# A change to a kernel

A Trainium2 kernel in Tile for eight cores. Each change is traced through the code before it is run; then its result is given, and at the end why.

## The inputs

From the reference program:

~~~python
kernel_name = 'mk_adj_resnorm_d1_adj_512_d124f0'
_drawn_inputs = setup_float32
def setup_float32(seed: int = 0):
    np.random.seed(seed)
    _w = jnp.asarray
    def _rec_inputs():
        import jax
        import jax.numpy as jnp
        _gk = jax.random.key(0)
        x = -0.0005963 + 1.001 * jax.random.normal(jax.random.fold_in(_gk, 1), (3327, 512), jnp.float32)
        _w = (1.0 + jnp.arange(3327, dtype=jnp.float32)) ** -0.5
        _w = _w / _w.mean()
        _pij = jnp.clip(0.00480914 * _w[:, None] * _w[None, :], 0.0, 1.0)
        _a = jax.random.uniform(jax.random.fold_in(_gk, 2), (3327, 3327)) < _pij
        _af = _a.astype(jnp.float32)
        adj = _af
        return x, adj
    x, adj = _rec_inputs()
    def _L0_gnn_setup():
        import jax, jax.numpy as jnp
        import numpy as np
        N = 6144
        D_IN = 512
        D_OUT = 512
        DENSITY = 0.005
        key = jax.random.key(0)
        ks = jax.random.split(key, 12)
        x = jax.random.normal(ks[0], (N, D_IN), dtype=jnp.float32)
        adj_a = (jax.random.uniform(ks[1], (N, N)) < DENSITY).astype(jnp.float32)
        adj_b = (jax.random.uniform(ks[2], (N, N)) < DENSITY).astype(jnp.float32)
        W_sa = jax.random.normal(ks[3], (D_IN, D_OUT), dtype=jnp.float32) * (1.414 / np.sqrt(D_IN + D_OUT))
        a_sa = jax.random.normal(ks[4], (1, 2 * D_OUT), dtype=jnp.float32) * (1.414 / np.sqrt(1 + 2 * D_OUT))
        stdv = 1.0 / np.sqrt(D_OUT)
        W_gcnb = jax.random.uniform(ks[5], (D_IN, D_OUT), minval=-stdv, maxval=stdv, dtype=jnp.float32)
        b_gcnb = jax.random.uniform(ks[6], (D_OUT,), minval=-stdv, maxval=stdv, dtype=jnp.float32)
        s = 1.0 / np.sqrt(2 * D_IN)
        Wa = jax.random.uniform(ks[7], (1, 2 * D_IN), minval=-s, maxval=s, dtype=jnp.float32)
        ba = jax.random.uniform(ks[8], (1,), minval=-s, maxval=s, dtype=jnp.float32)
        Wb = jax.random.uniform(ks[9], (1, 2 * D_IN), minval=-s, maxval=s, dtype=jnp.float32)
        bb = jax.random.uniform(ks[10], (1,), minval=-s, maxval=s, dtype=jnp.float32)
        return {'x': x, 'adj_a': adj_a, 'adj_b': adj_b, 'W_sa': W_sa, 'a_sa': a_sa, 'W_gcnb': W_gcnb, 'b_gcnb': b_gcnb, 'Wa': Wa, 'ba': ba, 'Wb': Wb, 'bb': bb}
    _L0_gnn_all = _L0_gnn_setup()
    _L0_gnn_in = {k: v for k, v in _L0_gnn_all.items() if k in ('W_sa', 'a_sa', 'W_gcnb', 'b_gcnb', 'Wa', 'ba', 'Wb', 'bb', )}
    del _L0_gnn_all
    return {
        "x": x,
        "adj": adj,
        "L0_gnn_W_sa": _L0_gnn_in["W_sa"],
        "L0_gnn_a_sa": _L0_gnn_in["a_sa"],
        "L0_gnn_W_gcnb": _L0_gnn_in["W_gcnb"],
        "L0_gnn_b_gcnb": _L0_gnn_in["b_gcnb"],
        "L0_gnn_Wa": _L0_gnn_in["Wa"],
        "L0_gnn_ba": _L0_gnn_in["ba"],
        "L0_gnn_Wb": _L0_gnn_in["Wb"],
        "L0_gnn_bb": _L0_gnn_in["bb"],
    }
def setup_float32(seed=0):
    import zlib
    import numpy as np
    out = dict(_drawn_inputs(seed))
    spreads = {}
    factors = {'L0_gnn_a_sa': 3.283, 'L0_gnn_b_gcnb': 21.63, 'L0_gnn_Wa': 3.196}
    for name, (base, spread) in spreads.items():
        noise = np.random.default_rng([zlib.crc32(name.encode()), seed]).standard_normal(out[name].shape)
        drawn = base * np.exp(spread * noise) if base else spread * noise
        out[name] = jnp.asarray(drawn.astype(out[name].dtype))
    for name, factor in factors.items():
        out[name] = (out[name] * factor).astype(out[name].dtype)
    return out
def setup_inputs():
    return {k: jnp.asarray(v).astype(jnp.bfloat16) for k, v in setup_float32(0).items()}
~~~

## The kernel

This version passes the check below.

~~~python
from concourse import bass, mybir
from concourse.expressions import smax
N = 3327
D = 512
NB = 26
RI = 416
JG = 832
TILES = [(0, 128), (128, 128), (256, 96), (352, 64)]
XCH = [(0, 4), (4, 8), (8, 14), (14, 20), (20, 26)]
ACH = [(0, 8), (8, 16), (16, 26)]
F32 = mybir.dt.float32
BF = mybir.dt.bfloat16
U16 = mybir.dt.int16
AF = mybir.ActivationFunctionType
OP = mybir.AluOpType
def input_shard_spec():
    return {}
def kernel(tc, ins, outs):
    nc = tc.nc
    x, adj = ins["x"], ins["adj"]
    wsa, asa = ins["L0_gnn_W_sa"], ins["L0_gnn_a_sa"]
    wg, bg = ins["L0_gnn_W_gcnb"], ins["L0_gnn_b_gcnb"]
    Wa, ba, Wb, bb = ins["L0_gnn_Wa"], ins["L0_gnn_ba"], ins["L0_gnn_Wb"], ins["L0_gnn_bb"]
    out = outs[0]
    def jbase(a):
        return JG * a - (1 if a == 3 else 0)
    from contextlib import ExitStack
    with ExitStack() as es:
        big = es.enter_context(tc.sbuf_pool(name="big", bufs=1))
        wk = es.enter_context(tc.sbuf_pool(name="wk", bufs=2))
        sm = es.enter_context(tc.sbuf_pool(name="sm", bufs=1))
        ps_sl = es.enter_context(tc.psum_pool(name="ps_sl", bufs=1))
        ps_misc = es.enter_context(tc.psum_pool(name="ps_misc", bufs=1))
        ps_st = es.enter_context(tc.psum_pool(name="ps_st", bufs=2))
        ps_acc = es.enter_context(tc.psum_pool(name="ps_acc", bufs=1))
        xs = big.tile([128, NB, D], BF, name="xs")
        adjn = big.tile([128, 13, JG], BF, name="adjn")
        at = big.tile([128, NB, RI], BF, name="at")
        mk = big.tile([128, NB, RI], U16, name="mk")
        ex = big.tile([128, NB, RI], BF, name="ex")
        ws = big.tile([128, 4, D], BF, name="ws")
        wgs = big.tile([128, 4, D], BF, name="wgs")
        a_b = sm.tile([128, 2 * D], BF, name="a_b")
        bg_b = sm.tile([128, D], BF, name="bg_b")
        wrow = sm.tile([16, 128], BF, name="wrow")
        gbias = sm.tile([128, 2], BF, name="gbias")
        pid = nc.sync.partition_id()
        st = nc.sync.snap(smax(pid * RI - 1, 0), min_val=0, max_val=7 * RI - 1)
        def load_x(eng, c):
            b0, b1 = XCH[c]
            for a in range(4):
                r0 = jbase(a) + 32 * b0
                eng.dma_start(
                    out=xs[32 * a:32 * a + 32, b0:b1, :],
                    in_=x[r0:r0 + 32 * (b1 - b0), :].rearrange("(b c) d -> c b d", c=32))
        def load_adj(eng, c):
            b0, b1 = ACH[c]
            for a in range(4):
                c0 = jbase(a) + 32 * b0
                eng.dma_start(
                    out=adjn[32 * a:32 * a + 32, :, 32 * b0:32 * b1],
                    in_=adj[bass.ds(st, RI), c0:c0 + 32 * (b1 - b0)].rearrange("(g r) c -> r g c", r=32))
        load_x(nc.scalar, 0)
        load_adj(nc.sync, 0)
        load_x(nc.scalar, 1)
        nc.gpsimd.dma_start(out=a_b[:], in_=asa[0:1, :].partition_broadcast(128))
        nc.gpsimd.dma_start(out=ws[:], in_=wsa[:, :].rearrange("(t p) o -> p t o", p=128))
        load_adj(nc.sync, 1)
        xo = []
        for t, (i0, n) in enumerate(TILES):
            xt = sm.tile([128, D], BF, name=f"xo{t}")
            nc.sync.dma_start(out=xt[:n, :], in_=x[bass.ds(st + i0, n), :])
            xo.append(xt)
        load_x(nc.scalar, 2)
        load_adj(nc.sync, 2)
        load_x(nc.scalar, 3)
        load_x(nc.scalar, 4)
        nc.gpsimd.dma_start(out=wrow[0:8, :], in_=Wa[0, :].rearrange("(t p) -> t p", p=128))
        nc.gpsimd.dma_start(out=wrow[8:16, :], in_=Wb[0, :].rearrange("(t p) -> t p", p=128))
        nc.gpsimd.dma_start(out=gbias[:, 0:1], in_=ba[None, :].partition_broadcast(128))
        nc.gpsimd.dma_start(out=gbias[:, 1:2], in_=bb[None, :].partition_broadcast(128))
        nc.gpsimd.dma_start(out=bg_b[:], in_=bg[None, :].partition_broadcast(128))
        nc.gpsimd.dma_start(out=wgs[:], in_=wg[:, :].rearrange("(t p) o -> p t o", p=128))
        ident_f = sm.tile([128, 128], F32, name="ident_f")
        nc.gpsimd.memset(ident_f[:], 1.0)
        nc.gpsimd.affine_select(out=ident_f[:], in_=ident_f[:], compare_op=OP.is_equal, fill=0.0,
                                base=0, pattern=[[-1, 128]], channel_multiplier=1)
        ident = sm.tile([128, 128], BF, name="ident")
        nc.gpsimd.tensor_copy(ident[:], ident_f[:])
        ones_f = sm.tile([128, 128], F32, name="ones_f")
        nc.gpsimd.memset(ones_f[:], 1.0)
        acc = sm.tile([128, RI], F32, name="acc")
        mhalf = sm.tile([128, 1], F32, name="mhalf")
        nc.gpsimd.memset(mhalf[:], -0.5)
        def transpose_adj(c):
            b0, b1 = ACH[c]
            if c == 0:
                nc.vector.memset(adjn[96:128, :, 0:1], 0.0)
            for b in range(b0, b1, 2):
                nc.vector.transpose(
                    at[:, b:b + 2, :].rearrange("p b (g r) -> p g b r", r=32),
                    adjn[:, :, 32 * b:32 * b + 64].rearrange("p g (b r) -> p g b r", r=32))
        psA = [ps_acc.tile([128, D], F32, name=f"psA{dt}") for dt in range(4)]
        def mm_a(b):
            for dt in range(4):
                nc.tensor.matmul(psA[dt][:, :RI], xs[:, b, 128 * dt:128 * dt + 128], at[:, b, :],
                                 start=(b == 0), stop=(b == NB - 1))
        transpose_adj(0)
        junk = sm.tile([128, D], F32, name="junk")
        v1c = sm.tile([128, 4], F32, name="v1c")
        v2c = sm.tile([128, 4], F32, name="v2c")
        dg = sm.tile([128, 4, 128], F32, name="dg")
        v2b = sm.tile([128, D], F32, name="v2b")
        v1w = sm.tile([128, 4, 2, 128], BF, name="v1w")
        v1lo = sm.tile([128, 4], F32, name="v1lo")
        v1h = sm.tile([128, 4], BF, name="v1h")
        sr = sm.tile([128, NB], F32, name="sr")
        for dt in range(4):
            nc.vector.tensor_tensor_reduce(out=junk[:], in0=ws[:, dt, :], in1=a_b[:, D:2 * D], scale=1.0, scalar=0.0,
                                           op0=OP.mult, op1=OP.add, accum_out=v2c[:, dt:dt + 1])
        for dt in range(4):
            nc.gpsimd.tensor_scalar(dg[:, dt, :], ident_f[:], v2c[:, dt:dt + 1], None, OP.mult)
        pv = ps_misc.tile([128, D], F32, name="pm")
        for dt in range(4):
            nc.tensor.matmul(pv[:, 128 * dt:128 * dt + 128], ones_f[:], dg[:, dt, :], start=True, stop=True)
        nc.scalar.copy(v2b[:], pv[:])
        for dt in range(4):
            nc.vector.tensor_tensor_reduce(out=junk[:], in0=ws[:, dt, :], in1=a_b[:, 0:D], scale=1.0, scalar=0.0,
                                           op0=OP.mult, op1=OP.add, accum_out=v1c[:, dt:dt + 1])
        nc.vector.tensor_copy(v1h[:], v1c[:])
        nc.vector.tensor_tensor(v1lo[:], v1c[:], v1h[:], OP.subtract)
        for dt in range(4):
            nc.gpsimd.tensor_scalar(v1w[:, dt, 0, :], ones_f[:], v1c[:, dt:dt + 1], None, OP.mult)
            nc.gpsimd.tensor_scalar(v1w[:, dt, 1, :], ones_f[:], v1lo[:, dt:dt + 1], None, OP.mult)
        xT = sm.tile([128, 4, RI], BF, name="xT")
        for dt in range(4):
            pt = ps_misc.tile([128, 1024], BF, name="pm")
            for t, (i0, n) in enumerate(TILES):
                nc.tensor.transpose(pt[:, i0:i0 + n], xo[t][:n, 128 * dt:128 * dt + 128], ident[:n, :n])
            nc.scalar.copy(xT[:, dt, :], pt[:, :RI])
        wT = sm.tile([128, 16], BF, name="wT")
        pw = ps_misc.tile([128, 1024], BF, name="pm")
        nc.tensor.transpose(pw[:, :16], wrow[:, :], ident[:16, :16])
        nc.scalar.copy(wT[:], pw[:, :16])
        psl = ps_sl.tile([128, D], F32, name="psl")
        for k in range(8):
            nc.tensor.matmul(psl[:, :RI], v1w[:, k // 2, k % 2, :], xT[:, k // 2, :], start=(k == 0), stop=(k == 7))
        slb = sm.tile([128, RI], F32, name="slb")
        nc.scalar.mul(slb[:], psl[:, :RI], 0.99)
        wx = sm.tile([128, 4, 3], BF, name="wx")
        nc.vector.tensor_copy(wx[:, :, 0], wT[:, 4:8])
        nc.vector.tensor_copy(wx[:, :, 1], wT[:, 12:16])
        nc.vector.tensor_copy(wx[:, :, 2], v1c[:])
        sr01 = sm.tile([128, NB], F32, name="sr01")
        for c in range(1, len(ACH)):
            transpose_adj(c)
        for b in range(NB):
            mm_a(b)
        for b in range(NB):
            nc.vector.tensor_tensor_reduce(out=junk[:], in0=xs[:, b, :], in1=v2b[:], scale=1.0, scalar=0.0,
                                           op0=OP.mult, op1=OP.add, accum_out=sr[:, b:b + 1])
        nc.vector.tensor_scalar(sr01[:], sr[:], 0.01, None, OP.mult)
        def make_e(b0, nb, c0, c1):
            w = c1 - c0
            tmp = wk.tile([128, 2, RI], F32, name="tmp")
            for k in range(nb):
                nc.vector.tensor_scalar(tmp[:, k, :w], slb[:, c0:c1], sr[:, b0 + k:b0 + k + 1], sr01[:, b0 + k:b0 + k + 1], OP.add, OP.max)
            nc.scalar.activation(ex[:, b0:b0 + nb, c0:c1], tmp[:, :nb, :w], AF.Exp, scale=-1.0)
            nc.vector.tensor_scalar(mk[:, b0:b0 + nb, c0:c1], at[:, b0:b0 + nb, c0:c1], 0.0, -1.0, OP.not_equal, OP.mult)
            e16 = ex[:, b0:b0 + nb, c0:c1].bitcast(U16)
            nc.vector.tensor_tensor(e16, e16, mk[:, b0:b0 + nb, c0:c1], OP.bitwise_and)
            for k in range(nb):
                b = b0 + k
                if b == 0:
                    nc.gpsimd.tensor_copy(acc[:, c0:c1], ex[:, b, c0:c1])
                else:
                    nc.gpsimd.tensor_tensor(acc[:, c0:c1], acc[:, c0:c1], ex[:, b, c0:c1], OP.add)
        for b in range(0, NB, 2):
            make_e(b, 2, 0, 128)
        for b in range(0, NB, 2):
            make_e(b, 2, 128, RI)
        y2 = sm.tile([128, 4, RI], BF, name="y2")
        for dt in range(4):
            nc.scalar.copy(y2[:, dt, :], psA[dt][:, :RI])
        half = sm.tile([128, 2], F32, name="half")
        nc.vector.tensor_scalar(half[:], gbias[:], 0.5, None, OP.mult)
        gates, bts, dens = [], [], []
        for t, (i0, n) in enumerate(TILES):
            pb = ps_st.tile([128, D], F32, name="pst")
            for dt in range(4):
                nc.tensor.matmul(pb[:n, :], y2[:, dt, i0:i0 + n], wgs[:, dt, :], start=(dt == 0), stop=(dt == 3))
            pg = ps_misc.tile([128, D], F32, name="pm")
            for dt in range(4):
                nc.tensor.matmul(pg[:n, 0:3], xT[:, dt, i0:i0 + n], wx[:, dt, :], start=(dt == 0), stop=False, skip_group_check=True)
            for dt in range(4):
                nc.tensor.matmul(pg[:n, 0:2], y2[:, dt, i0:i0 + n], wT[:, dt:dt + 9:8], start=False, stop=(dt == 3), skip_group_check=True)
            g = sm.tile([128, 2], F32, name=f"g{t}")
            for q in range(2):
                nc.scalar.activation(g[:n, q:q + 1], pg[:n, q:q + 1], AF.Tanh, bias=half[:n, q:q + 1], scale=0.5)
            nc.vector.tensor_scalar(g[:n, :], g[:n, :], 0.5, 0.5, OP.mult, OP.add)
            bt = sm.tile([128, D], F32, name=f"bt{t}")
            nc.vector.tensor_tensor(bt[:n, :], pb[:n, :], bg_b[:n, :], OP.add)
            nc.gpsimd.tensor_scalar(bt[:n, :], bt[:n, :], g[:n, 1:2], None, OP.mult)
            ep = sm.tile([128, 1], F32, name=f"ep{t}")
            nc.scalar.activation(ep[:n, :], pg[:n, 2:3], AF.Exp, scale=0.01)
            nc.vector.tensor_scalar(ep[:n, :], ep[:n, :], 1e-5, None, OP.mult)
            dens.append(ep)
            gates.append(g)
            bts.append(bt)
        for t, (i0, n) in enumerate(TILES):
            pe = ps_acc.tile([128, 4, n], F32, name=f"psA{t}")
            for b in range(NB):
                for dt in range(4):
                    nc.tensor.matmul(pe[:, dt, :], xs[:, b, 128 * dt:128 * dt + 128], ex[:, b, i0:i0 + n],
                                     start=(b == 0 and dt == 0), stop=(b == NB - 1), skip_group_check=True)
            pd = ps_misc.tile([128, D], F32, name="pm")
            nc.tensor.matmul(pd[:n, 0:1], acc[:, i0:i0 + n], ones_f[:, 0:1], start=True, stop=True)
            sa = sm.tile([128, 1], F32, name=f"sa{t}")
            nc.vector.tensor_tensor(sa[:n, :], pd[:n, 0:1], dens[t][:n, :], OP.add)
            nc.vector.reciprocal(sa[:n, :], sa[:n, :])
            nc.vector.tensor_tensor(sa[:n, :], sa[:n, :], gates[t][:n, 0:1], OP.mult)
            y1 = wk.tile([128, 4, 128], BF, name="y1")
            nc.vector.tensor_copy(y1[:, 0:2, :n], pe[:, 0:2, :])
            nc.scalar.copy(y1[:, 2:4, :n], pe[:, 2:4, :])
            pz = ps_st.tile([128, D], F32, name="pst")
            for dt in range(4):
                nc.tensor.matmul(pz[:n, :], y1[:, dt, :n], ws[:, dt, :], start=(dt == 0), stop=(dt == 3))
            z = wk.tile([128, D], F32, name="z")
            nc.vector.scalar_tensor_tensor(z[:n, :], pz[:n, :], sa[:n, :], bts[t][:n, :], OP.mult, OP.add)
            nc.scalar.activation(z[:n, :], z[:n, :], AF.Tanh, scale=0.5)
            y = wk.tile([128, D], F32, name="y")
            nc.vector.scalar_tensor_tensor(y[:n, :], z[:n, :], 0.5, xo[t][:n, :], OP.mult, OP.add)
            stt = sm.tile([128, 6], F32, name=f"st{t}")
            nc.vector.bn_stats(stt[:n, :], y[:n, :])
            mv = sm.tile([128, 2], F32, name=f"mv{t}")
            nc.vector.bn_aggr(mv[:n, :], stt[:n, :])
            rs = sm.tile([128, 1], F32, name=f"rs{t}")
            nc.vector.tensor_scalar(rs[:n, :], mv[:n, 1:2], 1e-5, None, OP.add)
            nc.gpsimd.tensor_tensor(rs[:n, :], rs[:n, :], mhalf[:n, :], OP.pow)
            res = sm.tile([n, D], BF, name=f"res{t}")
            nc.vector.tensor_scalar(res[:, :], y[:n, :], mv[:n, 0:1], rs[:n, :], OP.subtract, OP.mult)
            every = sm.tile([n, 8, D], BF, name=f"every{t}")
            with tc.collective(replica_groups=[list(range(8))], shared_outs=[every[:]], sems=1) as cc:
                (recv,) = cc.sems
                inc = cc.remote_dma_broadcast_einops(every[:], res[:], remote_sem=recv, repeat="R p f -> S p R f")
                cc.wait_inc(recv, inc, acquire=[every[:]])
            nc.sync.dma_start(out=out[i0:i0 + n, :], in_=every[:, 0, :])
            nc.scalar.dma_start(out=out[RI - 1:N, :].rearrange("(r q) d -> q r d", r=7)[i0:i0 + n],
                                in_=every[:, 1:8, :])
~~~

## The check

Each version is built for the chip and then run in the instruction-level simulator with its race detector on. The run must end, and the outputs must be finite and agree with the reference within bounds. A version can fail by a data race, a semaphore race, a deadlock, NaN or inf, wrong values, a read of memory that it has not written, or a refusal by the build. The simulator fills memory that was never written with NaN and refuses most reads of bytes that still belong to an earlier tile. Tile gives a tile its slot at its first write; tiles of one tag take their slots in the order in which the code first writes them, while other ready work may be reordered; a deadlock over slots is found when the kernel is built.

## Change 1, to the kernel above

~~~diff
--- before.py
+++ after.py
@@ -1,5 +1,6 @@
+from contextlib import ExitStack
 from concourse import bass, mybir
-from concourse.expressions import smax
+from concourse.expressions import smax, smin
 N = 3327
 D = 512
 NB = 26
@@ -10,12 +11,16 @@
 ACH = [(0, 8), (8, 16), (16, 26)]
 F32 = mybir.dt.float32
 BF = mybir.dt.bfloat16
-U16 = mybir.dt.int16
+I16 = mybir.dt.int16
 AF = mybir.ActivationFunctionType
 OP = mybir.AluOpType
+ET = mybir.EngineType
 def input_shard_spec():
     return {}
 def kernel(tc, ins, outs):
+    with ExitStack() as es:
+        body(tc, ins, outs, es)
+def body(tc, ins, outs, es):
     nc = tc.nc
     x, adj = ins["x"], ins["adj"]
     wsa, asa = ins["L0_gnn_W_sa"], ins["L0_gnn_a_sa"]
@@ -23,227 +28,262 @@
     Wa, ba, Wb, bb = ins["L0_gnn_Wa"], ins["L0_gnn_ba"], ins["L0_gnn_Wb"], ins["L0_gnn_bb"]
     out = outs[0]
     def jbase(a):
-        return JG * a - (1 if a == 3 else 0)
-    from contextlib import ExitStack
-    with ExitStack() as es:
-        big = es.enter_context(tc.sbuf_pool(name="big", bufs=1))
-        wk = es.enter_context(tc.sbuf_pool(name="wk", bufs=2))
-        sm = es.enter_context(tc.sbuf_pool(name="sm", bufs=1))
-        ps_sl = es.enter_context(tc.psum_pool(name="ps_sl", bufs=1))
-        ps_misc = es.enter_context(tc.psum_pool(name="ps_misc", bufs=1))
-        ps_st = es.enter_context(tc.psum_pool(name="ps_st", bufs=2))
-        ps_acc = es.enter_context(tc.psum_pool(name="ps_acc", bufs=1))
-        xs = big.tile([128, NB, D], BF, name="xs")
-        adjn = big.tile([128, 13, JG], BF, name="adjn")
-        at = big.tile([128, NB, RI], BF, name="at")
-        mk = big.tile([128, NB, RI], U16, name="mk")
-        ex = big.tile([128, NB, RI], BF, name="ex")
-        ws = big.tile([128, 4, D], BF, name="ws")
-        wgs = big.tile([128, 4, D], BF, name="wgs")
-        a_b = sm.tile([128, 2 * D], BF, name="a_b")
-        bg_b = sm.tile([128, D], BF, name="bg_b")
-        wrow = sm.tile([16, 128], BF, name="wrow")
-        gbias = sm.tile([128, 2], BF, name="gbias")
-        pid = nc.sync.partition_id()
-        st = nc.sync.snap(smax(pid * RI - 1, 0), min_val=0, max_val=7 * RI - 1)
-        def load_x(eng, c):
-            b0, b1 = XCH[c]
-            for a in range(4):
-                r0 = jbase(a) + 32 * b0
-                eng.dma_start(
-                    out=xs[32 * a:32 * a + 32, b0:b1, :],
-                    in_=x[r0:r0 + 32 * (b1 - b0), :].rearrange("(b c) d -> c b d", c=32))
-        def load_adj(eng, c):
-            b0, b1 = ACH[c]
-            for a in range(4):
-                c0 = jbase(a) + 32 * b0
-                eng.dma_start(
-                    out=adjn[32 * a:32 * a + 32, :, 32 * b0:32 * b1],
-                    in_=adj[bass.ds(st, RI), c0:c0 + 32 * (b1 - b0)].rearrange("(g r) c -> r g c", r=32))
-        load_x(nc.scalar, 0)
-        load_adj(nc.sync, 0)
-        load_x(nc.scalar, 1)
-        nc.gpsimd.dma_start(out=a_b[:], in_=asa[0:1, :].partition_broadcast(128))
-        nc.gpsimd.dma_start(out=ws[:], in_=wsa[:, :].rearrange("(t p) o -> p t o", p=128))
-        load_adj(nc.sync, 1)
-        xo = []
-        for t, (i0, n) in enumerate(TILES):
-            xt = sm.tile([128, D], BF, name=f"xo{t}")
-            nc.sync.dma_start(out=xt[:n, :], in_=x[bass.ds(st + i0, n), :])
-            xo.append(xt)
-        load_x(nc.scalar, 2)
-        load_adj(nc.sync, 2)
-        load_x(nc.scalar, 3)
-        load_x(nc.scalar, 4)
-        nc.gpsimd.dma_start(out=wrow[0:8, :], in_=Wa[0, :].rearrange("(t p) -> t p", p=128))
-        nc.gpsimd.dma_start(out=wrow[8:16, :], in_=Wb[0, :].rearrange("(t p) -> t p", p=128))
-        nc.gpsimd.dma_start(out=gbias[:, 0:1], in_=ba[None, :].partition_broadcast(128))
-        nc.gpsimd.dma_start(out=gbias[:, 1:2], in_=bb[None, :].partition_broadcast(128))
-        nc.gpsimd.dma_start(out=bg_b[:], in_=bg[None, :].partition_broadcast(128))
-        nc.gpsimd.dma_start(out=wgs[:], in_=wg[:, :].rearrange("(t p) o -> p t o", p=128))
-        ident_f = sm.tile([128, 128], F32, name="ident_f")
-        nc.gpsimd.memset(ident_f[:], 1.0)
-        nc.gpsimd.affine_select(out=ident_f[:], in_=ident_f[:], compare_op=OP.is_equal, fill=0.0,
-                                base=0, pattern=[[-1, 128]], channel_multiplier=1)
-        ident = sm.tile([128, 128], BF, name="ident")
-        nc.gpsimd.tensor_copy(ident[:], ident_f[:])
-        ones_f = sm.tile([128, 128], F32, name="ones_f")
-        nc.gpsimd.memset(ones_f[:], 1.0)
-        acc = sm.tile([128, RI], F32, name="acc")
-        mhalf = sm.tile([128, 1], F32, name="mhalf")
-        nc.gpsimd.memset(mhalf[:], -0.5)
-        def transpose_adj(c):
-            b0, b1 = ACH[c]
-            if c == 0:
-                nc.vector.memset(adjn[96:128, :, 0:1], 0.0)
-            for b in range(b0, b1, 2):
-                nc.vector.transpose(
-                    at[:, b:b + 2, :].rearrange("p b (g r) -> p g b r", r=32),
-                    adjn[:, :, 32 * b:32 * b + 64].rearrange("p g (b r) -> p g b r", r=32))
-        psA = [ps_acc.tile([128, D], F32, name=f"psA{dt}") for dt in range(4)]
-        def mm_a(b):
+        return JG * a - (1 if a >= 1 else 0)
+    big = es.enter_context(tc.sbuf_pool(name="big", bufs=1))
+    wk = es.enter_context(tc.sbuf_pool(name="wk", bufs=2))
+    sm = es.enter_context(tc.sbuf_pool(name="sm", bufs=1))
+    ps_misc = es.enter_context(tc.psum_pool(name="ps_misc", bufs=2))
+    ps_st = es.enter_context(tc.psum_pool(name="ps_st", bufs=2))
+    ps_acc = es.enter_context(tc.psum_pool(name="ps_acc", bufs=1))
+    es.enter_context(tc.manual_schedule(engines={ET.PE, ET.DVE, ET.Activation, ET.Pool, ET.SP}))
+    xs = big.tile([128, NB, D], BF, name="xs")
+    adjn = big.tile([128, 13, JG], BF, name="adjn")
+    at = big.tile([128, NB, RI], BF, name="at")
+    ex = big.tile([128, NB, RI], BF, name="ex")
+    ws = big.tile([128, 4, D], BF, name="ws")
+    wgs = big.tile([128, 4, D], BF, name="wgs")
+    bg_b = sm.tile([128, D], BF, name="bg_b")
+    wrow = sm.tile([24, 128], BF, name="wrow")
+    gbias = sm.tile([128, 2], BF, name="gbias")
+    ident_f = sm.tile([128, 128], F32, name="ident_f")
+    ident = sm.tile([128, 128], BF, name="ident")
+    ones_f = sm.tile([128, 1], F32, name="ones_f")
+    acc = sm.tile([128, RI], F32, name="acc")
+    mhalf = sm.tile([128, 1], F32, name="mhalf")
+    nc.gpsimd.memset(ident_f[:], 1.0)
+    nc.gpsimd.affine_select(out=ident_f[:], in_=ident_f[:], compare_op=OP.is_equal, fill=0.0,
+                            base=0, pattern=[[-1, 128]], channel_multiplier=1)
+    nc.vector.tensor_copy(ident[:], ident_f[:])
+    nc.gpsimd.memset(ones_f[:], 1.0)
+    nc.gpsimd.memset(mhalf[:], -0.5)
+    nc.scalar.dma_start(out=ws[:], in_=wsa[:, :].rearrange("(t p) o -> p t o", p=128))
+    nc.scalar.dma_start(out=wrow[0:8, :], in_=asa[0, :].rearrange("(t p) -> t p", p=128))
+    nc.scalar.dma_start(out=wrow[8:16, :], in_=Wa[0, :].rearrange("(t p) -> t p", p=128))
+    nc.scalar.dma_start(out=wrow[16:24, :], in_=Wb[0, :].rearrange("(t p) -> t p", p=128))
+    def load_x(eng, c):
+        b0, b1 = XCH[c]
+        for a in range(4):
+            r0 = jbase(a) + 32 * b0
+            eng.dma_start(
+                out=xs[32 * a:32 * a + 32, b0:b1, :],
+                in_=x[r0:r0 + 32 * (b1 - b0), :].rearrange("(b c) d -> c b d", c=32))
+    def load_adj(eng, c):
+        b0, b1 = ACH[c]
+        for a in range(4):
+            c0 = jbase(a) + 32 * b0
+            eng.dma_start(
+                out=adjn[32 * a:32 * a + 32, :, 32 * b0:32 * b1],
+                in_=adj[bass.ds(st, RI), c0:c0 + 32 * (b1 - b0)].rearrange("(g r) c -> r g c", r=32))
+    load_x(nc.scalar, 0)
+    pid = nc.sync.partition_id()
+    st = nc.sync.snap(smax(smin(pid * RI - smin(pid >> 1, 1), 7 * RI - 1), 0), min_val=0, max_val=7 * RI - 1)
+    load_adj(nc.sync, 0)
+    xo = []
+    for t, (i0, n) in enumerate(TILES):
+        xt = sm.tile([128, D], BF, name=f"xo{t}")
+        nc.sync.dma_start(out=xt[:n, :], in_=x[bass.ds(st + i0, n), :])
+        xo.append(xt)
+    load_x(nc.sync, 1)
+    load_adj(nc.sync, 1)
+    load_x(nc.sync, 2)
+    load_adj(nc.sync, 2)
+    load_x(nc.sync, 3)
+    load_x(nc.sync, 4)
+    nc.sync.dma_start(out=wgs[:], in_=wg[:, :].rearrange("(t p) o -> p t o", p=128))
+    nc.sync.dma_start(out=gbias[:, 0:1], in_=ba[None, :].partition_broadcast(128))
+    nc.sync.dma_start(out=gbias[:, 1:2], in_=bb[None, :].partition_broadcast(128))
+    nc.sync.dma_start(out=bg_b[:], in_=bg[None, :].partition_broadcast(128))
+    aw = sm.tile([128, 24], BF, name="aw")
+    wtt = sm.tile([128, 4, D], BF, name="wtt")
+    pw = ps_misc.tile([128, 1024], BF, name="pm")
+    nc.tensor.transpose(pw[:, :24], wrow[:, :], ident[:24, :24])
+    nc.scalar.copy(aw[:], pw[:, :24])
+    for q in range(2):
+        pq = ps_st.tile([128, 2, D], BF, name="pst")
+        for k in range(2):
             for dt in range(4):
-                nc.tensor.matmul(psA[dt][:, :RI], xs[:, b, 128 * dt:128 * dt + 128], at[:, b, :],
-                                 start=(b == 0), stop=(b == NB - 1))
-        transpose_adj(0)
-        junk = sm.tile([128, D], F32, name="junk")
-        v1c = sm.tile([128, 4], F32, name="v1c")
-        v2c = sm.tile([128, 4], F32, name="v2c")
-        dg = sm.tile([128, 4, 128], F32, name="dg")
-        v2b = sm.tile([128, D], F32, name="v2b")
-        v1w = sm.tile([128, 4, 2, 128], BF, name="v1w")
-        v1lo = sm.tile([128, 4], F32, name="v1lo")
-        v1h = sm.tile([128, 4], BF, name="v1h")
-        sr = sm.tile([128, NB], F32, name="sr")
-        for dt in range(4):
-            nc.vector.tensor_tensor_reduce(out=junk[:], in0=ws[:, dt, :], in1=a_b[:, D:2 * D], scale=1.0, scalar=0.0,
-                                           op0=OP.mult, op1=OP.add, accum_out=v2c[:, dt:dt + 1])
-        for dt in range(4):
-            nc.gpsimd.tensor_scalar(dg[:, dt, :], ident_f[:], v2c[:, dt:dt + 1], None, OP.mult)
-        pv = ps_misc.tile([128, D], F32, name="pm")
-        for dt in range(4):
-            nc.tensor.matmul(pv[:, 128 * dt:128 * dt + 128], ones_f[:], dg[:, dt, :], start=True, stop=True)
-        nc.scalar.copy(v2b[:], pv[:])
-        for dt in range(4):
-            nc.vector.tensor_tensor_reduce(out=junk[:], in0=ws[:, dt, :], in1=a_b[:, 0:D], scale=1.0, scalar=0.0,
-                                           op0=OP.mult, op1=OP.add, accum_out=v1c[:, dt:dt + 1])
-        nc.vector.tensor_copy(v1h[:], v1c[:])
-        nc.vector.tensor_tensor(v1lo[:], v1c[:], v1h[:], OP.subtract)
-        for dt in range(4):
-            nc.gpsimd.tensor_scalar(v1w[:, dt, 0, :], ones_f[:], v1c[:, dt:dt + 1], None, OP.mult)
-            nc.gpsimd.tensor_scalar(v1w[:, dt, 1, :], ones_f[:], v1lo[:, dt:dt + 1], None, OP.mult)
-        xT = sm.tile([128, 4, RI], BF, name="xT")
-        for dt in range(4):
-            pt = ps_misc.tile([128, 1024], BF, name="pm")
+                ot = 2 * q + k
+                nc.tensor.transpose(pq[:, k, 128 * dt:128 * dt + 128], ws[:, dt, 128 * ot:128 * ot + 128], ident[:, :])
+        if q == 0:
+            nc.scalar.copy(wtt[:, 0:2, :], pq[:])
+        else:
+            nc.vector.tensor_copy(wtt[:, 2:4, :], pq[:])
+    pv = ps_misc.tile([128, 4, 2], F32, name="pm")
+    for dt in range(4):
+        for ot in range(4):
+            nc.tensor.matmul(pv[:, dt, :], wtt[:, ot, 128 * dt:128 * dt + 128], aw[:, ot:ot + 5:4],
+                             start=(ot == 0), stop=(ot == 3))
+    vf = sm.tile([128, 4, 2], F32, name="vf")
+    vhl = sm.tile([128, 4, 2, 2], BF, name="vhl")
+    nc.vector.tensor_copy(vf[:], pv[:])
+    nc.vector.tensor_copy(vhl[:, :, :, 0], vf[:])
+    nc.vector.tensor_tensor(vhl[:, :, :, 1], vf[:], vhl[:, :, :, 0], OP.subtract)
+    psA = [ps_acc.tile([128, D], F32, name=f"psA{dt}") for dt in range(4)]
+    def mm_a(b, dt):
+        nc.tensor.matmul(psA[dt][:, :RI], xs[:, b, 128 * dt:128 * dt + 128], at[:, b, :],
+                         start=(b == 0), stop=(b == NB - 1))
+    def transpose_adj(b):
+        nc.vector.transpose(
+            at[:, b:b + 2, :].rearrange("p b (g r) -> p g b r", r=32),
+            adjn[:, :, 32 * b:32 * b + 64].rearrange("p g (b r) -> p g b r", r=32))
+    nc.vector.memset(adjn[32:64, :, 0:1], 0.0)
+    for b in range(0, 8, 2):
+        transpose_adj(b)
+    for b in range(0, 4):
+        for dt in range(4):
+            mm_a(b, dt)
+    xT = sm.tile([128, 4, RI], BF, name="xT")
+    for h in range(2):
+        pt = ps_st.tile([128, 2, D], BF, name="pst")
+        for k in range(2):
+            dt = 2 * h + k
             for t, (i0, n) in enumerate(TILES):
-                nc.tensor.transpose(pt[:, i0:i0 + n], xo[t][:n, 128 * dt:128 * dt + 128], ident[:n, :n])
-            nc.scalar.copy(xT[:, dt, :], pt[:, :RI])
-        wT = sm.tile([128, 16], BF, name="wT")
-        pw = ps_misc.tile([128, 1024], BF, name="pm")
-        nc.tensor.transpose(pw[:, :16], wrow[:, :], ident[:16, :16])
-        nc.scalar.copy(wT[:], pw[:, :16])
-        psl = ps_sl.tile([128, D], F32, name="psl")
-        for k in range(8):
-            nc.tensor.matmul(psl[:, :RI], v1w[:, k // 2, k % 2, :], xT[:, k // 2, :], start=(k == 0), stop=(k == 7))
-        slb = sm.tile([128, RI], F32, name="slb")
-        nc.scalar.mul(slb[:], psl[:, :RI], 0.99)
-        wx = sm.tile([128, 4, 3], BF, name="wx")
-        nc.vector.tensor_copy(wx[:, :, 0], wT[:, 4:8])
-        nc.vector.tensor_copy(wx[:, :, 1], wT[:, 12:16])
-        nc.vector.tensor_copy(wx[:, :, 2], v1c[:])
-        sr01 = sm.tile([128, NB], F32, name="sr01")
-        for c in range(1, len(ACH)):
-            transpose_adj(c)
+                nc.tensor.transpose(pt[:, k, i0:i0 + n], xo[t][:n, 128 * dt:128 * dt + 128], ident[:n, :n])
+        nc.scalar.copy(xT[:, 2 * h:2 * h + 2, :], pt[:, :, :RI])
+    psr = ps_misc.tile([32, 13, 2], F32, name="pm")
+    for q in range(13):
+        for dt in range(4):
+            nc.tensor.matmul(psr[:, q, :], xT[:, dt, 32 * q:32 * q + 32], vhl[:, dt, 1, :],
+                             start=(dt == 0), stop=(dt == 3))
+    srm = sm.tile([32, 13], F32, name="srm")
+    srh = sm.tile([32, 13], F32, name="srh")
+    nc.vector.tensor_copy(srh[:], psr[:, :, 0])
+    nc.vector.tensor_tensor(srm[:], srh[:], psr[:, :, 1], OP.add)
+    srg = sm.tile([32, 8, 13], F32, name="srg")
+    with tc.collective(replica_groups=[list(range(8))], shared_outs=[srg[:]], sems=1) as cc:
+        (recv,) = cc.sems
+        inc = cc.remote_dma_broadcast_einops(srg[:], srm[:], remote_sem=recv, repeat="R p f -> S p R f")
+        cc.wait_inc(recv, inc, acquire=[srg[:]])
+    psl = ps_misc.tile([128, D], F32, name="pm")
+    for k in range(8):
+        nc.tensor.matmul(psl[:, :RI], vhl[:, k // 2, 0, k % 2:k % 2 + 1].to_broadcast([128, 128]), xT[:, k // 2, :],
+                         start=(k == 0), stop=(k == 7))
+    slb = sm.tile([128, RI], F32, name="slb")
+    nc.scalar.mul(slb[:], psl[:, :RI], 0.99)
+    for b in range(8, 16, 2):
+        transpose_adj(b)
+    sr = sm.tile([128, NB], F32, name="sr")
+    sr01 = sm.tile([128, NB], F32, name="sr01")
+    for a in range(4):
+        nc.scalar.copy(sr[32 * a:32 * a + 32, :].rearrange("p (h f) -> p h f", h=2), srg[:, 2 * a:2 * a + 2, :])
+    nc.vector.tensor_scalar(sr01[:], sr[:], 0.01, None, OP.mult)
+    y2 = sm.tile([128, 4, RI], BF, name="y2")
+    def make_e(b0):
+        tmp = wk.tile([128, 2, RI], F32, name="tmp")
+        mk = wk.tile([128, 2, RI], I16, name="mk")
+        for k in range(2):
+            b = b0 + k
+            nc.vector.tensor_scalar(tmp[:, k, :], slb[:], sr[:, b:b + 1], sr01[:, b:b + 1], OP.add, OP.max)
+        nc.scalar.activation(ex[:, b0:b0 + 2, :], tmp[:], AF.Exp, scale=-1.0)
+        nc.vector.tensor_scalar(mk[:], at[:, b0:b0 + 2, :], 0.0, -1.0, OP.not_equal, OP.mult)
+        return mk
+    def mask_e(b0, mk):
+        e16 = ex[:, b0:b0 + 2, :].bitcast(I16)
+        nc.vector.tensor_tensor(e16, e16, mk[:], OP.bitwise_and)
+        for b in (b0, b0 + 1):
+            if b == 0:
+                nc.gpsimd.tensor_copy(acc[:], ex[:, b, :])
+            else:
+                nc.gpsimd.tensor_tensor(acc[:], acc[:], ex[:, b, :], OP.add)
+    for b in range(4, 16):
+        for dt in range(4):
+            mm_a(b, dt)
+    prev = None
+    for k in range(13):
+        mk = make_e(2 * k)
+        if k < 5:
+            transpose_adj(16 + 2 * k)
+            if k < 3:
+                for b in (16 + 2 * k, 17 + 2 * k):
+                    for dt in range(4):
+                        mm_a(b, dt)
+            if k == 4:
+                for dt in range(4):
+                    for b in range(NB - 4, NB):
+                        mm_a(b, dt)
+        if prev is not None:
+            mask_e(*prev)
+        prev = (2 * k, mk)
+        if k == 8:
+            for dt in range(4):
+                nc.scalar.copy(y2[:, dt, :], psA[dt][:, :RI])
+    mask_e(*prev)
+    half = sm.tile([128, 2], F32, name="half")
+    nc.vector.tensor_scalar(half[:], gbias[:], 0.5, None, OP.mult)
+    gates, bts, eps = [], [], []
+    def stage_b(t):
+        i0, n = TILES[t]
+        pb = ps_st.tile([128, D], F32, name="pst")
+        for dt in range(4):
+            nc.tensor.matmul(pb[:n, :], y2[:, dt, i0:i0 + n], wgs[:, dt, :], start=(dt == 0), stop=(dt == 3))
+        pg = ps_misc.tile([128, D], F32, name="pm")
+        for dt in range(4):
+            nc.tensor.matmul(pg[:n, 2:3], xT[:, dt, i0:i0 + n], vhl[:, dt, 0, 0:1], start=(dt == 0), stop=(dt == 3))
+        for dt in range(4):
+            nc.tensor.matmul(pg[:n, 0:2], xT[:, dt, i0:i0 + n], aw[:, 12 + dt:21 + dt:8], start=(dt == 0), stop=False)
+        for dt in range(4):
+            nc.tensor.matmul(pg[:n, 0:2], y2[:, dt, i0:i0 + n], aw[:, 8 + dt:17 + dt:8], start=False, stop=(dt == 3))
+        g = sm.tile([128, 2], F32, name=f"g{t}")
+        for q in range(2):
+            nc.scalar.activation(g[:n, q:q + 1], pg[:n, q:q + 1], AF.Tanh, bias=half[:n, q:q + 1], scale=0.5)
+        nc.gpsimd.tensor_scalar(g[:n, :], g[:n, :], 0.5, 0.5, OP.mult, OP.add)
+        ep = sm.tile([128, 1], F32, name=f"ep{t}")
+        nc.scalar.activation(ep[:n, :], pg[:n, 2:3], AF.Exp, scale=0.01)
+        bt = sm.tile([128, D], F32, name=f"bt{t}")
+        bm = wk.tile([128, D], F32, name="bm")
+        nc.scalar.activation(bt[:n, :], pb[:n, :], AF.Copy, scale=g[:n, 1:2])
+        nc.gpsimd.tensor_scalar(bm[:n, :], bg_b[:n, :], g[:n, 1:2], None, OP.mult)
+        nc.gpsimd.tensor_tensor(bt[:n, :], bt[:n, :], bm[:n, :], OP.add)
+        eps.append(ep)
+        gates.append(g)
+        bts.append(bt)
+    everys = [sm.tile([n, 8, D], BF, name=f"every{t}") for t, (i0, n) in enumerate(TILES)]
+    cc = es.enter_context(tc.collective(replica_groups=[list(range(8))], shared_outs=[e[:] for e in everys], sems=4))
+    def stage_a(t, pe):
+        i0, n = TILES[t]
+        y1 = wk.tile([128, 4, 128], BF, name="y1")
+        nc.vector.tensor_copy(y1[:, 0:2, :n], pe[:, 0:2, :])
+        nc.scalar.copy(y1[:, 2:4, :n], pe[:, 2:4, :])
+        pd = ps_misc.tile([128, D], F32, name="pm")
+        nc.tensor.matmul(pd[:n, 0:1], acc[:, i0:i0 + n], ones_f[:, 0:1], start=True, stop=True)
+        sa = sm.tile([128, 1], F32, name=f"sa{t}")
+        nc.vector.tensor_scalar(sa[:n, :], eps[t][:n, :], 1e-5, pd[:n, 0:1], OP.mult, OP.add)
+        nc.vector.reciprocal(sa[:n, :], sa[:n, :])
+        nc.vector.tensor_tensor(sa[:n, :], sa[:n, :], gates[t][:n, 0:1], OP.mult)
+        pz = ps_st.tile([128, D], F32, name="pst")
+        for dt in range(4):
+            nc.tensor.matmul(pz[:n, :], y1[:, dt, :n], ws[:, dt, :], start=(dt == 0), stop=(dt == 3))
+        z = wk.tile([128, D], F32, name="z")
+        nc.vector.scalar_tensor_tensor(z[:n, :], pz[:n, :], sa[:n, :], bts[t][:n, :], OP.mult, OP.add)
+        nc.scalar.activation(z[:n, :], z[:n, :], AF.Tanh, scale=0.5)
+        y = wk.tile([128, D], F32, name="y")
+        nc.vector.scalar_tensor_tensor(y[:n, :], z[:n, :], 0.5, xo[t][:n, :], OP.mult, OP.add)
+        stt = sm.tile([128, 6], F32, name=f"st{t}")
+        nc.vector.bn_stats(stt[:n, :], y[:n, :])
+        mv = sm.tile([128, 2], F32, name=f"mv{t}")
+        nc.vector.bn_aggr(mv[:n, :], stt[:n, :])
+        rs = sm.tile([128, 1], F32, name=f"rs{t}")
+        nc.vector.tensor_scalar(rs[:n, :], mv[:n, 1:2], 1e-5, None, OP.add)
+        nc.gpsimd.tensor_tensor(rs[:n, :], rs[:n, :], mhalf[:n, :], OP.pow)
+        res = sm.tile([n, D], BF, name=f"res{t}")
+        nc.vector.tensor_scalar(res[:, :], y[:n, :], mv[:n, 0:1], rs[:n, :], OP.subtract, OP.mult)
+        every = everys[t]
+        inc = cc.remote_dma_broadcast_einops(every[:], res[:], remote_sem=cc.sems[t], repeat="R p f -> S p R f")
+        cc.wait_inc(cc.sems[t], inc, acquire=[every[:]])
+        nc.sync.dma_start(out=out[i0:i0 + n, :], in_=every[:, 0, :])
+        nc.sync.dma_start(out=out[RI:2 * RI, :][i0:i0 + n, :], in_=every[:, 1, :])
+        nc.sync.dma_start(out=out[2 * RI - 1:N, :].rearrange("(r q) d -> q r d", r=6)[i0:i0 + n],
+                          in_=every[:, 2:8, :])
+    pend = None
+    for t, (i0, n) in enumerate(TILES):
+        pe = ps_acc.tile([128, 4, n], F32, name=f"psA{t}")
         for b in range(NB):
-            mm_a(b)
-        for b in range(NB):
-            nc.vector.tensor_tensor_reduce(out=junk[:], in0=xs[:, b, :], in1=v2b[:], scale=1.0, scalar=0.0,
-                                           op0=OP.mult, op1=OP.add, accum_out=sr[:, b:b + 1])
-        nc.vector.tensor_scalar(sr01[:], sr[:], 0.01, None, OP.mult)
-        def make_e(b0, nb, c0, c1):
-            w = c1 - c0
-            tmp = wk.tile([128, 2, RI], F32, name="tmp")
-            for k in range(nb):
-                nc.vector.tensor_scalar(tmp[:, k, :w], slb[:, c0:c1], sr[:, b0 + k:b0 + k + 1], sr01[:, b0 + k:b0 + k + 1], OP.add, OP.max)
-            nc.scalar.activation(ex[:, b0:b0 + nb, c0:c1], tmp[:, :nb, :w], AF.Exp, scale=-1.0)
-            nc.vector.tensor_scalar(mk[:, b0:b0 + nb, c0:c1], at[:, b0:b0 + nb, c0:c1], 0.0, -1.0, OP.not_equal, OP.mult)
-            e16 = ex[:, b0:b0 + nb, c0:c1].bitcast(U16)
-            nc.vector.tensor_tensor(e16, e16, mk[:, b0:b0 + nb, c0:c1], OP.bitwise_and)
-            for k in range(nb):
-                b = b0 + k
-                if b == 0:
-                    nc.gpsimd.tensor_copy(acc[:, c0:c1], ex[:, b, c0:c1])
-                else:
-                    nc.gpsimd.tensor_tensor(acc[:, c0:c1], acc[:, c0:c1], ex[:, b, c0:c1], OP.add)
-        for b in range(0, NB, 2):
-            make_e(b, 2, 0, 128)
-        for b in range(0, NB, 2):
-            make_e(b, 2, 128, RI)
-        y2 = sm.tile([128, 4, RI], BF, name="y2")
-        for dt in range(4):
-            nc.scalar.copy(y2[:, dt, :], psA[dt][:, :RI])
-        half = sm.tile([128, 2], F32, name="half")
-        nc.vector.tensor_scalar(half[:], gbias[:], 0.5, None, OP.mult)
-        gates, bts, dens = [], [], []
-        for t, (i0, n) in enumerate(TILES):
-            pb = ps_st.tile([128, D], F32, name="pst")
             for dt in range(4):
-                nc.tensor.matmul(pb[:n, :], y2[:, dt, i0:i0 + n], wgs[:, dt, :], start=(dt == 0), stop=(dt == 3))
-            pg = ps_misc.tile([128, D], F32, name="pm")
-            for dt in range(4):
-                nc.tensor.matmul(pg[:n, 0:3], xT[:, dt, i0:i0 + n], wx[:, dt, :], start=(dt == 0), stop=False, skip_group_check=True)
-            for dt in range(4):
-                nc.tensor.matmul(pg[:n, 0:2], y2[:, dt, i0:i0 + n], wT[:, dt:dt + 9:8], start=False, stop=(dt == 3), skip_group_check=True)
-            g = sm.tile([128, 2], F32, name=f"g{t}")
-            for q in range(2):
-                nc.scalar.activation(g[:n, q:q + 1], pg[:n, q:q + 1], AF.Tanh, bias=half[:n, q:q + 1], scale=0.5)
-            nc.vector.tensor_scalar(g[:n, :], g[:n, :], 0.5, 0.5, OP.mult, OP.add)
-            bt = sm.tile([128, D], F32, name=f"bt{t}")
-            nc.vector.tensor_tensor(bt[:n, :], pb[:n, :], bg_b[:n, :], OP.add)
-            nc.gpsimd.tensor_scalar(bt[:n, :], bt[:n, :], g[:n, 1:2], None, OP.mult)
-            ep = sm.tile([128, 1], F32, name=f"ep{t}")
-            nc.scalar.activation(ep[:n, :], pg[:n, 2:3], AF.Exp, scale=0.01)
-            nc.vector.tensor_scalar(ep[:n, :], ep[:n, :], 1e-5, None, OP.mult)
-            dens.append(ep)
-            gates.append(g)
-            bts.append(bt)
-        for t, (i0, n) in enumerate(TILES):
-            pe = ps_acc.tile([128, 4, n], F32, name=f"psA{t}")
-            for b in range(NB):
-                for dt in range(4):
-                    nc.tensor.matmul(pe[:, dt, :], xs[:, b, 128 * dt:128 * dt + 128], ex[:, b, i0:i0 + n],
-                                     start=(b == 0 and dt == 0), stop=(b == NB - 1), skip_group_check=True)
-            pd = ps_misc.tile([128, D], F32, name="pm")
-            nc.tensor.matmul(pd[:n, 0:1], acc[:, i0:i0 + n], ones_f[:, 0:1], start=True, stop=True)
-            sa = sm.tile([128, 1], F32, name=f"sa{t}")
-            nc.vector.tensor_tensor(sa[:n, :], pd[:n, 0:1], dens[t][:n, :], OP.add)
-            nc.vector.reciprocal(sa[:n, :], sa[:n, :])
-            nc.vector.tensor_tensor(sa[:n, :], sa[:n, :], gates[t][:n, 0:1], OP.mult)
-            y1 = wk.tile([128, 4, 128], BF, name="y1")
-            nc.vector.tensor_copy(y1[:, 0:2, :n], pe[:, 0:2, :])
-            nc.scalar.copy(y1[:, 2:4, :n], pe[:, 2:4, :])
-            pz = ps_st.tile([128, D], F32, name="pst")
-            for dt in range(4):
-                nc.tensor.matmul(pz[:n, :], y1[:, dt, :n], ws[:, dt, :], start=(dt == 0), stop=(dt == 3))
-            z = wk.tile([128, D], F32, name="z")
-            nc.vector.scalar_tensor_tensor(z[:n, :], pz[:n, :], sa[:n, :], bts[t][:n, :], OP.mult, OP.add)
-            nc.scalar.activation(z[:n, :], z[:n, :], AF.Tanh, scale=0.5)
-            y = wk.tile([128, D], F32, name="y")
-            nc.vector.scalar_tensor_tensor(y[:n, :], z[:n, :], 0.5, xo[t][:n, :], OP.mult, OP.add)
-            stt = sm.tile([128, 6], F32, name=f"st{t}")
-            nc.vector.bn_stats(stt[:n, :], y[:n, :])
-            mv = sm.tile([128, 2], F32, name=f"mv{t}")
-            nc.vector.bn_aggr(mv[:n, :], stt[:n, :])
-            rs = sm.tile([128, 1], F32, name=f"rs{t}")
-            nc.vector.tensor_scalar(rs[:n, :], mv[:n, 1:2], 1e-5, None, OP.add)
-            nc.gpsimd.tensor_tensor(rs[:n, :], rs[:n, :], mhalf[:n, :], OP.pow)
-            res = sm.tile([n, D], BF, name=f"res{t}")
-            nc.vector.tensor_scalar(res[:, :], y[:n, :], mv[:n, 0:1], rs[:n, :], OP.subtract, OP.mult)
-            every = sm.tile([n, 8, D], BF, name=f"every{t}")
-            with tc.collective(replica_groups=[list(range(8))], shared_outs=[every[:]], sems=1) as cc:
-                (recv,) = cc.sems
-                inc = cc.remote_dma_broadcast_einops(every[:], res[:], remote_sem=recv, repeat="R p f -> S p R f")
-                cc.wait_inc(recv, inc, acquire=[every[:]])
-            nc.sync.dma_start(out=out[i0:i0 + n, :], in_=every[:, 0, :])
-            nc.scalar.dma_start(out=out[RI - 1:N, :].rearrange("(r q) d -> q r d", r=7)[i0:i0 + n],
-                                in_=every[:, 1:8, :])
+                nc.tensor.matmul(pe[:, dt, :], xs[:, b, 128 * dt:128 * dt + 128], ex[:, b, i0:i0 + n],
+                                 start=(b == 0 and dt == 0), stop=(b == NB - 1), skip_group_check=True)
+            if t == 0 and b in (7, 12, 17, 22):
+                stage_b((b - 7) // 5)
+            if t > 0 and b == 7:
+                stage_a(*pend)
+        pend = (t, pe)
+    stage_a(*pend)
~~~

### Trace

1. Hunks in order.
 - `smin`, `ET` and `I16` come in (`I16` renames the old int16 alias); the body moves into `body(..., es)`.
 - `jbase` subtracts 1 for `a >= 1`.
 - Pools: `ps_sl` is gone, `ps_misc` has 2 bufs, and `manual_schedule` is entered for five engines.
 - Full-size `mk`, `a_b`, `dg`, `v2b`, `v1w` and `junk` are gone; `wrow` has 24 rows; `ones_f` is [128,1].
 - Loads are re-queued, and `st` has a new formula.
 - v1 and v2 come from PE transposes of `ws` (`wtt`, `pv`, `vhl`).
 - `sr` comes from per-core dots (`psr`, `srm`) gathered by a collective into `srg`.
 - `psl` takes a broadcast stationary operand.
 - `make_e` and `mask_e` are split, with `mk` in `wk`.
 - `stage_b` and `stage_a` are interleaved with the `pe` matmuls; one collective has four semaphores; three output DMAs per tile.

2. Does the row split still cover 3327 rows? `st` = min(416p − min(p>>1,1), 2911). p=0 gives 0, p=1 gives 416, p=2 gives 831, p=3 gives 1247, p=7 gives 2911. The last read ends at 2911+416 = 3327, in bounds. `jbase` gives 0, 831, 1663, 2495, and the last block ends at 2495+832 = 3327. Only row 831 appears twice, as column 831 of group 0 and column 0 of group 1. `nc.vector.memset(adjn[32:64, :, 0:1], 0.0)` zeroes the copy in group 1, after `load_adj(nc.sync, 0)` and before `transpose_adj(0)`. These are tracked accesses to one tile, and the start partition 32 is a quadrant. The count closes.

3. Does gathered `sr` line up with `xs`? `srm[c,q]` is the dot for row st+32q+c. `sr[32a+c, 13h+q]` takes `srg[c, 2a+h, q]`. For a=1, h=0, core 2 starts at 831 = `jbase(1)`; for h=1, core 3 starts at 1247 = 831+13·32. For a=3, cores 6 and 7 start at 2495 and 2911. All match `jbase(a)+32b+c` with b=13h+q. The index R is the absolute core, since the old output code sent slot 0 to `out[i0:...]`.

4. Is the v computation right? `wtt[o, ot, 128dt+p]` = W[128dt+p, 128ot+o]. `aw[:, ot:ot+5:4]` picks columns ot and ot+4, the two halves of `asa`. Each `pv[:, dt, :]` group opens and stops before the next starts in that bank. A later start clears only bits, and the Trainium skill's PSUM page says the cleared region keeps its data. `vf` is then split into high and low bf16. `psr` uses both parts of v2 (index 1), and `psl` uses both parts of v1 over k=0..7. `srh` copies one PSUM column to SBUF before the add, so that add has one PSUM input.

5. Are the gate columns right? `wrow` rows 8–15 are Wa and 16–23 are Wb. `aw[:, 12+dt:21+dt:8]` gives 12+dt and 20+dt, tiles 4–7 of each; at dt=3, 15 and 23. `aw[:, 8+dt:17+dt:8]` gives 8+dt and 16+dt. Both agree with the old `wx` and `wT` use. In `pg`, column 2 finishes before columns 0:2 start; the later start leaves column 2's data in place, and no later matmul adds to it.

6. Does every block of `at` exist before use? Transposes run 0–6, 8–14, then 16+2k for k=0..4, ending at 24. `mm_a` covers 0–3, 4–15, 16–21 (k<3) and 22–25 at k==4, after the transposes of 22 and 24. So psA starts at b=0 and stops at b=25, each once per dt. `make_e(24)` at k=12 comes long after.

7. Can fixed order plus slots deadlock? `mk` has two slots. The third `mk` is first written in `make_e(4)`, k=2; its slot's previous user is `mk` 0, last read by `mask_e(0)` in trip k=1, earlier on DVE. `tmp` waits only on an earlier exp on ACT. Tag `pm`, two slots: `pw`, `pv`, `psr`, `psl`, then `pg` and `pd`; the first four are each freed by an ACT or DVE read that depends on no later PE work. Tag `pst`: `pq` twice, `pt` twice, then `pb` and `pz`. The third `pb` waits for `bt0` on ACT, which waits for `g0` on Pool, fed by `pg0` earlier on PE. No edge goes back.

8. Does the reuse of psA0 by `pe` block? Its first write waits for `y2` copies on ACT, placed at k==8, whose inputs are the k==4 matmuls. ACT's exp at k≤8 needs DVE work not dependent on `pe`. `stage_b(0)` runs at b==7, after `y2`; at b = 7, 12, 17, 22 the index is 0, 1, 2, 3, so `gates`, `eps` and `bts` are full before `stage_a(0)` at t=1. The last `stage_a` follows the loop.

9. Does `pe` accumulation survive interleaving? `stage_b` writes `pst` and `pm` banks; banks total 2+2+4 = 8. `pe` clears its own bank at b=0, dt=0 over all four quadrants; dt 1–3 overwrite clear bits, then add.

10. Collectives: could one core wait on another that waits back? Every core sends `srm` before its `wait_inc`, and sends tile t before waiting on `cc.sems[t]`. The order is the same on all cores, and a semaphore serves one tile. How the builder treats compute issued inside the open four-semaphore context is not printed.

11. New operands. `AF.Copy` with `scale=g[:n, 1:2]` is a per-partition pointer, which the Trainium skill's ScalarE page allows in general. `pd[:n, 0:1]` as a pointer scalar lies in PSUM on VectorE with an SBUF tensor; the PSUM page does not count pointer scalars toward the one-PSUM-input limit. `to_broadcast([128, 128])` gives a step of 0 along the stationary columns, and partitions still come from dim 0. GpSimd touches only `bg_b`, `g`, `bm`, `bt`, `acc` and `rs`, all SBUF. `sr` copies write partitions from 32a, quadrant starts.

12. Outputs: 416 rows at 0, 416 at 416, and 6·416 = 2496 from 831 to 3327. Row 831 is written by core 1's slot at t=3 and by core 2's slot at t=0. Both hold the same row's result, and both DMAs write a tracked `out` from `nc.sync`; the passing code overlapped row 415 likewise, and here Tile's write tracking orders the pair.

13. Space: the removed `mk` alone gives back 21632 bytes, more than `wtt` 4096, `bm` 4096, small `mk` 3328 and the rest.

14. Weighing: no fault is certain on any schedule. The riskiest new access is the read of `srg` into `sr`, closed by `cc.wait_inc(recv, inc, acquire=[srg[:]])`. The remaining doubt is builder acceptance of the long-lived collective and of the pointer and broadcast operands. The forecast is a pass.

Verdict before the run: it passes the check (chance of passing: 73 in 100).

### Result

The version passed the check.

## Why change 1 passed

A near version read memory that it had not written, or went out of bounds:

~~~text
concourse.bass_interp.WorkerFailure: Worker process crashed during simulation: 1 (exit code 1), 2 (exit code 1), 3 (exit code 1), 4 (exit code 1), 5 (exit code 1), 6 (exit code 1), 7 (exit code 1), 8 (exit code 1)
Worker 1 raised RuntimeError: Attempt to read data for sbuf tensor at_116 (id: 8) accessed memory that's uninitialized
(The other workers' errors are in this exception's `raised`, and on stderr.)
~~~

From that version to this one:

~~~diff
--- before.py
+++ after.py
@@ -186,9 +186,6 @@
             else:
                 nc.gpsimd.tensor_tensor(acc[:], acc[:], ex[:, b, :], OP.add)
-    for b in range(4, NB - 4):
-        for dt in range(4):
-            mm_a(b, dt)
-    for dt in range(4):
-        for b in range(NB - 4, NB):
+    for b in range(4, 16):
+        for dt in range(4):
             mm_a(b, dt)
     prev = None
@@ -197,4 +194,12 @@
         if k < 5:
             transpose_adj(16 + 2 * k)
+            if k < 3:
+                for b in (16 + 2 * k, 17 + 2 * k):
+                    for dt in range(4):
+                        mm_a(b, dt)
+            if k == 4:
+                for dt in range(4):
+                    for b in range(NB - 4, NB):
+                        mm_a(b, dt)
         if prev is not None:
             mask_e(*prev)
~~~

The easiest place to break was the order in which `at` is filled and read. Each `transpose_adj(b)` writes blocks b and b+1: the calls before the loop fill blocks 0–15, and the loop fills 16+2k and 17+2k for k=0..4, so blocks 24 and 25 come last.

In this version `for b in range(4, 16):` stops at the blocks already transposed. Blocks 16–21 are multiplied right after `transpose_adj(16 + 2 * k)` under `if k < 3:`. Blocks 22–25 wait for `if k == 4:`, after the transposes of 22 and 24.

The near version ran `for b in range(4, NB - 4):` and then blocks 22–25 before that loop, so `mm_a` for block 16 and up was written ahead of any write of those blocks. The message names `at` (`at_116`) as read while uninitialized; the block is not named, likely 16, the first one unwritten. The rule, taken from code and message together: a read written ahead of its producer has no earlier write to depend on, so nothing makes it wait for that producer. The simulator then finds bytes never written.

On a chip. No chip run of this version is shown, and a pass in the simulator leaves that open.

The trace in hindsight. The forecast was right. Step 6 decided it: it counted transposes against `mm_a` blocks and found each written first.

Step 11 is false in one detail: GpSimd does not touch only the tiles it lists, since it also writes `ident_f`, `ones_f` and `mhalf` and reads `ex`; these are in SBUF too, so its conclusion stands.

Step 13 holds: 26·416·2 = 21632 is the one removed `mk`, `tmp` is unchanged, and `wtt` 4·512·2 = 4096, `bm` 2·512·4 = 4096 and the small `mk` 2·2·416·2 = 3328 are right. No number fails on recount: `st`, `jbase`, banks 2+2+4 and the gate columns agree with the code.

The pass settles the doubts of steps 10 and 11 for the builder: the open four-semaphore collective, the broadcast stationary operand and the PSUM pointer scalar were accepted. Step 10's waits hold no engine by themselves; later reads of `srg` and `every` wait.

To carry over. When matmuls are hoisted or interleaved under a manual schedule, list for each block index the write and the read in written order, and check that every index is produced above its first read.
